# A change to a kernel

A Trainium2 kernel in raw Bass. Each change is traced through the code before it is run; then its result is given, and at the end why.

## The inputs

From the reference program:

~~~python
kernel_name = 'mk_seq_preln_d2_jaxref_r8_2044e9'
~~~

The reference program's inputs, by name, type and shape:

~~~text
L0_attn_hidden_states: float32 [8, 256, 128]
L0_attn_W_qkv: float32 [2048, 128]
L0_attn_conv_w: float32 [2048, 1, 4]
L0_attn_W_z: float32 [1024, 128]
L0_attn_W_b: float32 [16, 128]
L0_attn_W_a: float32 [16, 128]
L0_attn_dt_bias: float32 [16]
L0_attn_A_log: float32 [16]
L0_attn_norm_weight: float32 [64]
L0_attn_W_out: float32 [128, 1024]
L0_ffn_gate_w: float32 [8, 128]
L0_ffn_gate_b: float32 [8]
L0_ffn_w1: float32 [8, 128, 176]
L0_ffn_b1: float32 [8, 176]
L0_ffn_w3: float32 [8, 128, 176]
L0_ffn_b3: float32 [8, 176]
L0_ffn_w2: float32 [8, 176, 128]
L0_ffn_b2: float32 [8, 128]
L0_ffn_sw1: float32 [128, 176]
L0_ffn_sb1: float32 [176]
L0_ffn_sw3: float32 [128, 176]
L0_ffn_sb3: float32 [176]
L0_ffn_sw2: float32 [176, 128]
L0_ffn_sb2: float32 [128]
L1_attn_ln1_g: float32 [128]
L1_attn_ln1_b: float32 [128]
L1_attn_ln2_g: float32 [128]
L1_attn_ln2_b: float32 [128]
L1_attn_Wqkv: float32 [128, 384]
L1_attn_Wo: float32 [128, 128]
L1_attn_W1: float32 [128, 512]
L1_attn_b1: float32 [512]
L1_attn_W2: float32 [512, 128]
L1_attn_b2: float32 [128]
L1_ffn_shared_up: float32 [1, 128, 512]
L1_ffn_shared_down: float32 [1, 512, 128]
L1_ffn_routed_up: float32 [8, 128, 512]
L1_ffn_routed_down: float32 [8, 512, 128]
L1_ffn_router_w: float32 [128, 8]
~~~

## The kernel

This version passes the check below. Parts that the changes do not touch are left out, as marked.

~~~python
from contextlib import ExitStack
import numpy as np
import concourse.bass as bass
from concourse import mybir
F32 = mybir.dt.float32
BF16 = mybir.dt.bfloat16
ALU = mybir.AluOpType
ACT = mybir.ActivationFunctionType
X_AXIS = mybir.AxisListType.X
XY_AXIS = mybir.AxisListType.XY
P = 128
SEQS, SEQ = 8, 256
CH = SEQ // P
PAIRS, G = SEQS // 2, 2 * CH
KH, VH, DH = 8, 16, 64
QK_TILES, V_TILES = 4, 8
MIX = 2 * QK_TILES + V_TILES
NP = MIX // 2
TAPS = 4
BATCH = 4
NB = VH // BATCH
BLOCK = 32
QUADS = P // BLOCK
HEADS = CH * VH
# ... lines 25 to 27 left out
UP0 = 14
AH, AD, AP = 16, 8, 32
AG = 4
HT1 = 4
NEG = -1e30
C_ID, C_UPTO, C_BEYOND = 0, 128, 256
# ... lines 34 to 40 left out
NORMS = ((0, G), (0, CH), (0, CH), (CH, G), (CH, G), (0, G), (0, G))
# ... lines 42 to 51 left out
PROJ_UP, PROJ_DOWN = (1, 2, 3, 5), 6
MLP_DOWN = 5
LEVEL32 = (7, 5)
# ... lines 55 to 64 stand in the diff
ARENA = 44032
AT_MIX, AT_REST = 11520, 13568
AT_PAIR = AT_MIX + UP0 * P
def constants():
# ... lines 69 to 77 left out
    for j in range(CH):
        for q, scale in enumerate((AD ** -0.5, 1.0)):
            at = (j * 2 + q) * AD
# ... lines 81 to 88 left out
        self.engine, self.sem, self.seq, self.per_seq, self.n = engine, sem, seq, per_seq, 0
# ... lines 90 to 95 left out
def program(nc, t, out):
    with ExitStack() as ctx:
# ... lines 98 to 102 left out
        ident, upto, beyond = con[:, C_ID:C_ID + P], con[:, C_UPTO:C_UPTO + P], con[:, C_BEYOND:C_BEYOND + P]
# ... lines 104 to 107 left out
        w_ba = sb("w_ba", [P, 2 * VH])
# ... lines 109 to 128 left out
        h_tok = sb("h_tok", [P, G, P])
# ... lines 130 to 135 left out
        def carve(phase, shape, at=None):
            n = int(np.prod(shape))
            if at is None:
                at = taken[phase]
# ... lines 140 to 146 left out
        at = carve(1, [HEADS, P])
# ... lines 148 to 167 left out
        mix_qk = [carve(1, [2 * QK_TILES, SEQ])]
        mix_v = carve(1, [V_TILES, SEQ])
        hT3 = carve(1, [3, SEQ])
        dm = [carve(1, [HEADS, P])]
# ... lines 172 to 180 left out
        log_decay = [sb(f"log_decay{r}", [P, CH, VH]) for r in range(2)]
        log_beta = [sb(f"log_beta{r}", [P, CH, VH]) for r in range(2)]
        ends = [sb(f"ends{r}", [P, 2, VH]) for r in range(2)]
# ... lines 184 to 186 left out
        k_tok = carve(1, [QK_TILES, P])
        v_tok = carve(1, [CH, VH, DH])
# ... lines 189 to 193 left out
        gm = [inv[:, 16 * r:16 * (r + 1), :].rearrange("p i j -> p (i j)") for r in range(2)]
# ... lines 195 to 197 left out
        hzT = w_eps[:, :, :].rearrange("p (m a) d -> p m (a d)", a=2)
# ... lines 199 to 238 left out
        ps = ctx.enter_context(nc.psum_tensor("ps", [P, 8, 512], F32))
# ... lines 240 to 259 left out
        def after(engine, name, count):
            if count > 0:
                engine.wait_ge(s[name], count)
        def stages(it):
            return 0 <= it < SEQS, 0 <= it + 1 < SEQS, 0 <= it + 2 < SEQS
        def squared(i):
            return dm[i % 2][:, 0:VH // 2, :].rearrange("p h (a d) -> p (h a) d", d=DH)
# ... lines 267 to 273 stand in the diff
            return ap.unsqueeze(1).to_broadcast([ap.shape[0], n, ap.shape[1]])
        def over_last(ap, n):
# ... lines 276 to 289 stand in the diff
            sp.dma_start(x_ln[:, :, :], tokens(t["x"], 0)).then_inc(s["ln_loaded"], 16)
            sp.dma_start(w_ba[:, :], t["w_ba"]).then_inc(s["w_a_in"], 16)
            sp.dma_start(w_mix, t["w_mix"]).then_inc(s["w_a_in"], 16)
# ... lines 293 to 295 left out
            for it in range(-2, SEQS):
# ... lines 297 to 304 left out
                if has_i:
                    sp.wait_ge(s["x_updated"], CH * (it + 1))
# ... lines 307 to 309 left out
                if it + 2 == SEQS - 1:
                    sp.wait_ge(s["mix_psum"], NP * SEQS)
                    sp.dma_start(w1, t["w1"]).then_inc(s["w1_in"], 16)
# ... lines 313 to 335 left out
        def _(pool):
            for dst, name in ((w3[:, :], "w3"), (b1[:, :], "b1"), (b3[:, :], "b3"),
                              (w2[:, :, :], "w2"), (gate_w[:, :], "gate_w")):
                pool.dma_start(dst, t[name]).then_inc(s["w_b_in"], 16)
            pool.dma_start(gate_b[:, :], t["gate_b"].partition_broadcast(P)).then_inc(s["w_b_in"], 16)
# ... lines 341 to 344 left out
            pool.dma_start(w2r[0:H1R, 0:E:2, :], t["w2r"][0:H1R, 0:E // 2, :]).then_inc(s["w_b_in"], 16)
            pool.dma_start(w2r[DH:DH + H1R, 1:E:2, :], t["w2r"][DH:DH + H1R, 0:E // 2, :]).then_inc(s["w_b_in"], 16)
            pool.dma_start(w2r[0:H1R, E, :], t["w2r"][0:H1R, E // 2, :]).then_inc(s["w_b_in"], 16)
            pool.dma_start(b2[0:E + 1, :], t["b2"]).then_inc(s["w_b_in"], 16)
# ... lines 349 to 363 left out
            def masked_decays(n, k):
                c, b = k // NB, k % NB
                if k == 0:
                    pool.wait_ge(s["logdec_ready"], n + 1)
                    after(pool, "uc_ready", n)
                if k == 2:
# ... lines 370 to 377 stand in the diff
                hs = slice(BATCH * b, BATCH * (b + 1))
                pool.tensor_tensor(w_eps[:, hs, :], eps[:, hs, :], over_last(ends[i % 2][:, 1, hs], DH), ALU.mult)\
                    .then_inc(s["we_ready"], 1)
# ... lines 381 to 383 left out
            def inverse_root(i, k):
                lo, hi = NORMS[k]
                pool.wait_ge(s["ln_var"], i * N_LN + k + 1)
                pool.tensor_tensor(rstd[:, lo:hi], var_eps[:, lo:hi], half_power[:, lo:hi], ALU.pow)\
# ... lines 388 to 409 left out
            def pair_layers(it, more):
# ... lines 411 to 419 left out
                pool.tensor_tensor(x2[:, :, :], x2[:, :, :], h_tok[:, :, :], ALU.add).then_inc(s["h_pool"], 1)
# ... lines 421 to 428 left out
        def _(act):
# ... lines 430 to 441 left out
            act.wait_ge(s["alog_split"], 2)
            act.activation(exp_a[:, :, :], exp_a[:, :, :], ACT.Exp).then_inc(s["setup_act"], 1)
            act.wait_ge(s["setup_pool"], 3)
# ... lines 445 to 451 stand in the diff
                act.activation(exp_out[:, :, :], exp_in[:, :, :], ACT.Exp).then_inc(s["exp_done"], 1)
            def decay_matrix(n, k):
                c, b = k // NB, k % NB
                if b == 0:
                    after(act, "o_psum", 4 * (n - 2) + 2 * (c + 1))
# ... lines 457 to 471 stand in the diff
                if p == 0:
                    after(act, "qs_psum", 2 * (f - 1))
                if p == QK_TILES:
                    after(act, "vtok_psum", 4 * f)
                for j in range(2):
                    m = 2 * p + j
                    act.activation(conv_tile(f, m), ps[:, PAIR_BANK[p], j * SEQ:(j + 1) * SEQ], ACT.Copy,
                                   scale=conv_w[:, m, TAPS - 1:TAPS]).then_inc(s["seeded"], 1)
            def silu(f, p):
                act.wait_ge(s["conv_done"], NP * f + p + 1)
                if p < QK_TILES:
                    both = mix_qk[f % 2][:, 2 * p:2 * p + 2, :]
                else:
                    both = mix_v[:, 2 * p - 2 * QK_TILES:2 * p - 2 * QK_TILES + 2, :]
                act.activation(both, both, ACT.Silu).then_inc(s["qk_silu" if p < QK_TILES else "v_silu"], 1)
# ... lines 487 to 498 stand in the diff
                act.wait_ge(s["at_ready"], CH * NB * n + NB * (c + 1))
                after(act, "b32_psum", 2 * n)
                after(act, "um_blocks", QUADS * n)
                for q in range(QUADS):
                    r = slice(BLOCK * q, BLOCK * (q + 1))
                    act.activation(atc[r, hs, :], at[r, hs, r], ACT.Copy).then_inc(s["atc_ready"], 1)
            def solved32(n, c):
                act.wait_ge(s["a32_psum"], 2 * n + c + 1)
                after(act, "b32_psum", 2 * n)
                act.wait_ge(s["sum_psum"], CH * NB * (n + 1))
# ... lines 509 to 514 left out
            def unit_blocks(n, q):
# ... lines 516 to 518 left out
                act.activation(um[r, :, r], uc[r, :, :], ACT.Copy, scale=-1.0).then_inc(s["um_blocks"], 1)
            def merged32(n, c):
# ... lines 521 to 527 left out
                act.activation(um[0:32, hs, 32:64], src[0:32], ACT.Copy, scale=-1.0).then_inc(s["u32_ready"], 1)
# ... lines 529 to 534 left out
            def merged64(n, c, g):
                hs = slice(VH * c + 8 * g, VH * c + 8 * (g + 1))
                act.wait_ge(s["b64_psum"], 4 * n + 2 * c + g + 1)
                act.activation(um[0:64, hs, 64:128], ps[0:64, MERGE64[2 * c + g], :].rearrange("p (h d) -> p h d", d=DH), ACT.Copy)\
                    .then_inc(s["u64_ready"], 1)
            def solutions(i, c):
                if c == 0:
                    after(act, "o_psum", 4 * i)
                else:
                    act.wait_ge(s["o_psum"], 4 * i + 2)
                    act.wait_ge(s["we_ready"], NB * (i + 1))
# ... lines 546 to 555 left out
            def end_state(i):
                act.wait_ge(s["s_psum"], i + 1)
                after(act, "qs_psum", 2 * i)
                act.activation(state[:, :, :], ps[:, 6, :].rearrange("p (a b) -> p a b", b=P), ACT.Copy)\
                    .then_inc(s["s_ready"], 1)
            def squares(i, c):
                act.wait_ge(s["hz_ready"], 4 * i + 2 * (c + 1))
                after(act, "o_var", CH * i + c)
                act.activation(squared(i), hz_slot(i, c), ACT.Square).then_inc(s["hz_sq"], 1)
            def turned_heads(i, c, j):
                act.wait_ge(s["hzT_psum"], 4 * i + 2 * c + j + 1)
                if c == 0:
# ... lines 568 to 574 stand in the diff
                act.activation(hT0, ps[:, FIRST_TURN[i > 0], :], ACT.Copy).then_inc(s["hT_ready"], 1)
            def gate_of_tile(p, k):
                act.wait_ge(s["up_psum"], p * UP0 + k + 1)
                act.activation(gate3[k % 3], ps[:, up_bank(p, k) + 1, :], ACT.Identity, bias=b3[:, UP_ORDER[k]:UP_ORDER[k] + 1])\
                    .then_inc(s["gate_done"], 1)
            def hidden_tiles_of(p, k):
                act.wait_ge(s["prod_ready"], p * UP0 + k + 1)
                act.activation(hid0[:, UP_ORDER[k] - 1:UP_ORDER[k] + 1, :], prod[prod_of(p, k)], ACT.Silu)\
                    .then_inc(s["hid_ready"], 1)
            def router(p, k):
                act.wait_ge(s["shift_ready"], p * N_RT + k + 1)
                act.activation(rexp[:, :, :], logit[:, :, :], ACT.Exp).then_inc(s["rexp_done"], 1)
            for it in range(-2, SEQS):
# ... lines 588 to 661 left out
                if it == SEQS - 2:
                    turned_first(0)
                    act.wait_ge(s["w_b_in"], 16 * 10)
# ... lines 665 to 716 left out
            def pair_layers(it, more):
                def transpose_out(k, gb=None):
                    act.wait_ge(s["hT_psum"], it * N_HT + k + 1)
                    src = ps[:, 7, :]
                    if gb is None:
                        act.activation(hT_m, src, ACT.Copy).then_inc(s["hT_ready"], 1)
                    else:
                        act.activation(hT, src, ACT.Identity, bias=ln_gb[:, 2 * gb + 1:2 * gb + 2],
                                       scale=ln_gb[:, 2 * gb:2 * gb + 1]).then_inc(s["hT_ready"], 1)
# ... lines 726 to 760 left out
                def probabilities(u):
                    if u >= 2:
                        act.wait_ge(s["av_psum"], it * UNITS + u - 1)
                    for j in range(4):
                        act.wait_ge(s["st_psum"], (it * UNITS + u) * 4 + j + 1)
                        act.activation(probsT[u % 2][:, j, :], ps[:, 4 + j, :], ACT.Exp).then_inc(s["probs_ready"], 1)
# ... lines 767 to 777 left out
                act.activation(a_outT, ps[:, 4, :], ACT.Copy).then_inc(s["aoT_ready"], 1)
# ... lines 779 to 797 left out
        def _(pe):
# ... lines 799 to 803 left out
            for bank in LEVEL32:
                for h in range(BATCH):
                    pe.transpose(ps[:, bank, h * P:(h + 1) * P], ident, ident)
# ... lines 807 to 821 stand in the diff
                if has_f:
# ... lines 823 to 831 stand in the diff
                    pe.wait_ge(s["z_done"], 4 * n + j + 1)
                elif has_i:
                    pe.wait_ge(s["hz_ready"], 4 * i + 3 + j)
                pe.matmul(ps[:, (7, 5)[j], :], hT3[:, n % 3, c * P:(c + 1) * P], w_z[:, 512 * j:512 * (j + 1)],
                          start=True, stop=True).then_inc(s["z_psum"], 1)
            def project(f, p, n, has_n):
                if p >= 5:
                    pe.wait_ge(s["conv_done"], NP * f + p - 1)
                elif not has_n:
                    pe.wait_ge(s["exp_in_ready"], f + 1)
                elif p < 2:
                    pe.wait_ge(s["dm_ready"], CH * NB * n + p + 7)
                elif p == 2:
                    pe.wait_ge(s["pt_ready"], CH * NB * (n + 1))
                else:
                    pe.wait_ge(s["vtok_ready"], 4 * (n + 1))
                for j in range(2):
                    m = 2 * p + j
                    mm = pe.matmul(ps[:, PAIR_BANK[p], j * SEQ:(j + 1) * SEQ], w_mix[:, m * P:(m + 1) * P], hT3[:, f % 3, :],
                                   start=True, stop=True)
                mm.then_inc(s["mix_psum"], 1)
            def decay_sums(n, k):
                if k < 2:
                    pe.wait_ge(s["conv_done"], NP * n + k + 1)
                else:
                    pe.wait_ge(s["dm_ready"], CH * NB * n + k - 1)
                pe.matmul(ps[:, k % 2, :].rearrange("p (h n) -> p h n", h=BATCH), causal_bf[:, 0, :],
                          over_heads(ident_bf[:, :], BATCH), start=True, stop=False, skip_group_check=True)
                pe.wait_ge(s["gm_ready"], CH * NB * n + k + 1)
                pe.matmul(ps[:, k % 2, :], beyond, gm[k % NB], start=False, stop=True, skip_group_check=True)\
                    .then_inc(s["sum_psum"], 1)
            def key_products(n, k):
                c, b = k // NB, k % NB
# ... lines 865 to 879 stand in the diff
                if c == 0 and j == 0:
                    pe.wait_ge(s["v_silu"], (NP - QK_TILES) * (n + 1))
                    pe.wait_ge(s["gam_ready"], n + 1)
                    if has_f:
                        pe.wait_ge(s["exp_in_ready"], f + 1)
                elif c == 0:
                    pe.wait_ge(s["pt_ready"], CH * NB * (n + 1))
                elif j == 0:
                    pe.wait_ge(s["ktok_ready"], n + 1)
# ... lines 889 to 900 stand in the diff
                    pe.wait_ge(s["tt_ready"], n + 1)
                pe.wait_ge(s["z_done"], 4 * n + 3 + c)
                for h in range(VH):
                    v = VH * c + h
                    o = slice(BLOCK * h, BLOCK * (h + 1))
                    pe.matmul(ps[32:64, LEVEL32[c], o], at[0:32, v, 32:64], tt[0:32, v, 0:32], start=True, stop=True)
                    mm = pe.matmul(ps[96:128, LEVEL32[c], o], at[64:96, v, 96:128], tt[64:96, v, 0:32], start=True, stop=True)
# ... lines 908 to 927 left out
            def solve64(i, n, g, has_i):
                if g == 0 and has_i:
                    pe.wait_ge(s["x_updated"], CH * i + 1)
# ... lines 931 to 943 left out
            def merge64(n, g):
                pe.wait_ge(s["x64_ready"], 4 * n + 4)
                if g == 1:
                    pe.wait_ge(s["u64_ready"], 4 * n + 1)
                for h in range(8):
                    mm = merge_head64(n, 1, g, h)
                mm.then_inc(s["b64_psum"], 1)
            def solve(i, c, g):
# ... lines 952 to 960 stand in the diff
                        pe.wait_ge(s["qs_done"], 2 * i + 1)
                for h in range(8):
                    v = 8 * g + h
                    mm = pe.matmul(ps[:, 5 + g, h * DH:(h + 1) * DH], um[:, VH * c + v, :], v_tok[:, c, v, :],
# ... lines 965 to 977 left out
            def end_state(i):
                pe.wait_ge(s["ktok_ready"], i + 1)
                pe.wait_ge(s["we_ready"], NB * (i + 1))
# ... lines 981 to 986 left out
            def from_state(i, first, banks, frees, done):
                for free, count in frees:
                    pe.wait_ge(s[free], count)
                for m in range(QK_TILES):
                    for g in range(2):
                        r = DH * g
                        mm = pe.matmul(ps[:, banks[g], m * P:(m + 1) * P], mix_qk[i % 2][r:r + DH, first + m, P:2 * P],
# ... lines 994 to 1015 stand in the diff
                pe.wait_ge(s["hzT_ready"], 4 * i + 2 * (c + 1))
                if c == 1 and has_n:
                    pe.wait_ge(s["u64_ready"], 4 * (i + 2))
                if c == 1:
                    pe.wait_ge(s["hz_ready"], 4 * i + 3)
                for m in range(V_TILES):
                    mm = pe.matmul(ps[:, 6 + c, 0:P], hzT[:, m, :], w_out[:, m, :], start=(m == 0), stop=(m == V_TILES - 1))
                mm.then_inc(s["y_psum"], 1)
            def turn_first(i):
                pe.wait_ge(s["h_ready"], i * N_LN + 1)
                if i == 0:
                    pe.wait_ge(s["dm_ready"], CH * NB * SEQS)
                for c in range(G):
                    mm = pe.transpose(ps[:, FIRST_TURN[i > 0], c * P:(c + 1) * P], h_tok[:, c, :], ident)
                mm.then_inc(s["hT_psum"], 1)
            def route_first(p):
                pe.wait_ge(s["w_b_in"], 16 * 10)
# ... lines 1033 to 1040 stand in the diff
                mm.then_inc(s["lg_psum"], 1)
            def up_tile(p, k):
                if p == 0 and k >= 2:
                    pe.wait_ge(s["prod_ready"], k - 1)
                elif p > 0 and k >= 3:
                    pe.wait_ge(s["prod_ready"], p * UP0 + k - 2)
# ... lines 1047 to 1052 left out
            for it in range(-2, SEQS):
# ... lines 1054 to 1068 left out
                if has_n:
                    decay_sums(n, 7)
                    key_products(n, 6)
# ... lines 1072 to 1082 stand in the diff
                    v_tokens(n, f, 0, 1, has_f)
                if has_i:
                    outputs(i, 0, 0)
# ... lines 1086 to 1091 stand in the diff
                if has_i:
                    pe.wait_ge(s["s_ready"], i + 1)
                    from_state(i, QK_TILES, (7, 5), (("hz_ready", 4 * i + 1), ("hz_ready", 4 * i + 2)), "ks_psum")
# ... lines 1095 to 1097 left out
                if has_f:
                    project(f, 1, n, has_n)
# ... lines 1100 to 1107 left out
                if has_f:
                    project(f, 2, n, has_n)
# ... lines 1110 to 1112 left out
                if has_f:
                    project(f, 3, n, has_n)
                if has_i:
                    outputs(i, 1, 1)
# ... lines 1117 to 1127 stand in the diff
                    project_out(i, n, 0, has_n)
                if has_n:
                    for c in range(CH):
# ... lines 1131 to 1140 left out
                if has_f:
                    decay_sums(f, 0)
                    project(f, 5, n, has_n)
# ... lines 1144 to 1150 stand in the diff
                    project(f, 6, n, has_n)
# ... lines 1152 to 1157 stand in the diff
                if has_n:
                    merge64(n, 0)
                if it == SEQS - 2:
# ... lines 1161 to 1169 left out
                    key_products(f, 2)
                    decay_sums(f, 3)
                if it == SEQS - 1:
# ... lines 1173 to 1180 stand in the diff
                    up_tile(0, 12)
            project_out(SEQS - 1, SEQS, 1, False)
            up_tile(0, 13)
            def pair_layers(it, more):
                def turn_tokens(k, src, ln):
                    pe.wait_ge(s["h_ready"], it * N_LN + ln + 1)
                    for c in range(G):
                        mm = pe.transpose(ps[:, 7, c * P:(c + 1) * P], src[:, c, :], ident)
                    mm.then_inc(s["hT_psum"], 1)
                    pe.wait_ge(s["hT_ready"], it * N_HT + k + 1)
# ... lines 1191 to 1194 left out
                if it > 0:
                    route_first(it)
                    for k in range(UP0):
                        up_tile(it, k)
                else:
                    pe.wait_ge(s["x_updated"], CH * SEQS)
                pe.wait_ge(s["rw_ready"], it * N_RT + 1)
                for c in range(G):
                    mm = pe.transpose(ps[0:E + 1, 6, c * P:(c + 1) * P], rw[:, c, :], ident)
                mm.then_inc(s["rwT_psum"], 1)
                pe.wait_ge(s["prod_ready"], it * UP0 + UP0 - 2)
                for c in range(G):
                    cs = slice(c * P, (c + 1) * P)
                    if c == 3:
                        pe.wait_ge(s["merged"], it * G + 1)
                    for e in range(E):
                        if c == 0 and e % 2 == 0:
                            pe.wait_ge(s["hid_ready"], it * UP0 // 2 + 3 + e // 2)
                        o = ps[:, DOWN0[c] + e % 2, (e // 2) * P:(e // 2 + 1) * P]
                        pe.matmul(o, hid0[:, e, cs], w2[:, e, :], start=True, stop=False)
                        pe.matmul(o, hid0[:, E + e // 2, cs], w2r[:, e, :], start=False, stop=True)
                    if c == 0:
                        pe.wait_ge(s["hid_ready"], (it + 1) * UP0 // 2)
# ... lines 1218 to 1223 left out
                    pe.matmul(o, rwT[:, cs], b2[:, :], start=False, stop=True).then_inc(s["down_psum"], 1)
# ... lines 1225 to 1416 left out
        def _(dve):
            dve.wait_ge(s["consts_in"], 16)
            dve.tensor_copy(ident_bf[:, :], ident).then_inc(s["setup_dve"], 1)
            dve.tensor_copy(causal_bf[:, :, :], over_heads(con[:, C_CAUSAL:C_CAUSAL + P], AG)).then_inc(s["setup_dve"], 1)
# ... lines 1421 to 1428 left out
            def norm_before(me, src, chunks, prefix):
                lo, hi = chunks
# ... lines 1431 to 1437 left out
                dve.tensor_scalar(var_eps[:, lo:hi], mv[:, lo:hi, 1], 1e-5, None, ALU.add).then_inc(s[prefix + "ln_var"], 1)
            def norm_after(me, src, dst, chunks, prefix, count):
                dve.wait_ge(s[prefix + "ln_rstd"], count)
                for c in range(*chunks):
                    ins = dve.tensor_scalar(dst[:, c, :], src[:, c, :], mv[:, c, 0:1], rstd[:, c:c + 1],
# ... lines 1443 to 1445 left out
                ins.then_inc(s[prefix + "h_ready"], 1)
# ... lines 1447 to 1453 left out
            def convolve(me, f, p):
                dve.wait_ge(s["seeded"], f * MIX + 2 * p + 2)
                for sh in range(1, TAPS):
                    if sh > 1:
                        me.settle()
                    for j in range(2):
                        m = 2 * p + j
                        ins = dve.scalar_tensor_tensor(
                            conv_tile(f, m)[:, sh:SEQ], ps[:, PAIR_BANK[p], j * SEQ:(j + 1) * SEQ - sh],
                            conv_w[:, m, TAPS - 1 - sh:TAPS - sh], conv_tile(f, m)[:, sh:SEQ], ALU.mult, ALU.add)
                        if sh < TAPS - 1:
                            me.did(ins)
                ins.then_inc(s["conv_done"], 1)
# ... lines 1467 to 1473 stand in the diff
                dve.scalar_tensor_tensor(exp_in[:, :, :], pre[:, :, :], -1.0, pre[:, :, :], ALU.mult, ALU.min)\
                    .then_inc(s["exp_in_ready"], 1)
            def log_decays(me, i, part):
                u = exp_out[:, :, :]
                ld = log_decay[i % 2][:, :, :]
# ... lines 1479 to 1493 left out
                if part == 2:
# ... lines 1495 to 1500 left out
                    after(dve, "gm_ready", CH * NB * (i - 1))
                    after(dve, "gam_psum", i - 1)
                    after(dve, "dm_ready", CH * NB * (i - 1))
                    me.did(dve.tensor_scalar(log_beta[i % 2][:, :, :], sp_p[:, :, 0:VH], -1.0, None, ALU.mult))
                    me.did(dve.tensor_tensor(ld, sp_p[:, :, VH:2 * VH], over_heads(exp_a[:, 0, :], CH), ALU.mult))
                    me.settle()
                    me.did(dve.tensor_scalar(ld, ld, 1e4, -1.0, ALU.min, ALU.mult))
                    me.settle()
                    me.did(dve.tensor_tensor(ld, ld, over_heads(exp_a[:, 1, :], CH), ALU.mult))
# ... lines 1510 to 1523 stand in the diff
                if first == 0:
                    dve.wait_ge(s["atc_ready"], 2 * QUADS * (n + 1))
                    assert me.n == 0
                    me.did(dve.transpose(inv, atc[:, :, :].rearrange("p b i -> p i b")))
                for j in range(max(first, 1), last):
# ... lines 1529 to 1531 left out
                    me.did(dve.tensor_tensor(tmp, inv[:, j + 1:BLOCK, j:j + 1].to_broadcast([P, rows, j]),
# ... lines 1533 to 1558 left out
            def sum_squares(me, i, c):
# ... lines 1560 to 1562 left out
                dve.tensor_scalar(ssq[:, :], ssq[:, :], 1.0 / DH, 1e-6, ALU.mult, ALU.add).then_inc(s["o_var"], 1)
# ... lines 1564 to 1567 left out
            def residual(i, c):
# ... lines 1569 to 1572 left out
                dve.tensor_tensor(x_res[:, c, :], ps[:, 6 + c, 0:P], x_in[:, c, :], ALU.add)\
                    .then_inc(s["x_updated"], 1)
# ... lines 1575 to 1596 left out
            def route(me, it, k, with_bias):
# ... lines 1598 to 1636 left out
                dve.tensor_tensor(chosen_weights, score[:, :, :], is2[:, :, :], ALU.mult).then_inc(s["rw_ready"], 1)
            def product_of_tile(p, k):
                dve.wait_ge(s["gate_done"], p * UP0 + k + 1)
                if k % 2 == 0 and k >= (4 if p > 0 else 2):
                    dve.wait_ge(s["hid_ready"], p * UP0 // 2 + k // 2 - (1 if p > 0 else 0))
                dve.scalar_tensor_tensor(prod[prod_of(p, k)][:, k % 2, :], ps[:, up_bank(p, k), :],
                                         b1[:, UP_ORDER[k]:UP_ORDER[k] + 1], gate3[k % 3], ALU.add, ALU.mult)\
                    .then_inc(s["prod_ready"], 1)
            me = Steps(dve, s["first_step"], 0, 0)
            for it in range(-2, SEQS):
# ... lines 1647 to 1724 left out
                if it == SEQS - 2:
                    first_norm(me, 0, 0)
                    first_norm(me, 0, 1)
                    dve.wait_ge(s["w_b_in"], 16 * 10)
# ... lines 1729 to 1738 left out
            def pair_layers(it, more):
                me = me2
                def accumulate(p, e, bank):
# ... lines 1742 to 1749 left out
                    for c in range(G):
                        ins = dve.scalar_tensor_tensor(x_m[:, c, :], ps[:, bank, c * P:(c + 1) * P],
# ... lines 1752 to 1754 left out
                    ins.then_inc(s["mdown_used"], 1)
# ... lines 1756 to 1766 left out
                for half in range(2):
# ... lines 1768 to 1771 left out
                    for e in range(E):
                        for c in chunks:
                            me.settle(0 if e == E - 1 and c == chunks[-1] else CH - 1)
                            o = ps[:, DOWN0[c] + e % 2, (e // 2) * P:(e // 2 + 1) * P]
                            ins = dve.scalar_tensor_tensor(x2[:, c, :], o, rw[:, c, e:e + 1], x2[:, c, :], ALU.mult, ALU.add)
                            if e < E - 1:
                                me.did(ins)
                            else:
                                ins.then_inc(s["merged"], 1)
# ... lines 1781 to 1788 left out
                for c in range(G):
                    dve.wait_ge(s["vaug_ready"], it * G + c + 1)
                    qk = ps[:, c, 0:2 * P].rearrange("p (q h d) -> p q h d", q=2, d=AD)
# ... lines 1792 to 1804 left out
                for u in range(UNITS):
# ... lines 1806 to 1809 left out
                    heads = qk_tok[:, sq * CH + c, 0, AG * g0:AG * (g0 + n), AD].rearrange("p (g j) -> p j g", j=4)
                    dve.tensor_reduce(heads, sc, X_AXIS, ALU.max, negate=True).then_inc(s["max_ready"], 1)
# ... lines 1812 to 1818 left out
                for c in range(G):
# ... lines 1820 to 1823 left out
                    ins = dve.tensor_tensor(a_out[:, c, :, :], av[:, :, 0:AD], over_last(a_den[:, c, :], AD), ALU.mult)
                    if c < G - 1:
                        me.did(ins)
                ins.then_inc(s["aout_ready"], 1)
# ... lines 1828 to 1917 left out
~~~

## The check

Each version is built for the chip and then run in the instruction-level simulator with its race detector on. The run must end, and the outputs must be finite and agree with the reference within bounds. A version can fail by a data race, a semaphore race, a deadlock, NaN or inf, wrong values, a read of memory that it has not written, or a refusal by the build. The simulator fills memory that was never written with NaN and refuses most reads of bytes that still belong to an earlier tile.

## Change 1, to the kernel above

~~~diff
--- before.py
+++ after.py
@@ -55,10 +55,12 @@
 LEVEL64 = (6, 7, 5, 6)
 MERGE64 = (7, 5, 6, 7)
 INV_STEPS = 2 * BLOCK - 2
-PAIR_BANK = (0, 1, 2, 4, 3, 4, 3, 4)
-KK_BANK = (2, 4)
+PAIR_BANK = (0, 1, 3, 4, 2, 4, 2, 4)
+KK_BANKS = ((3, 4), (5, 6))
+HT_BANKS = ((6, 6), (7, 2))
+V_BANKS = (2, 4)
 BA_AT = 256
-FIRST_TURN, FIRST_LOGITS = (0, 7), (4, 6)
+FIRST_TURN, FIRST_LOGITS = (0, 7), (2, 6)
 UP_ORDER = (*range(E, E + 4), *range(E), E + 4, E + 5)
 AHEAD = 1
 DOWN0 = (4, 0, 2, 4)
@@ -267,7 +269,7 @@
         def hz_slot(i, c):
             return hz[:, (CH * i + c) % 3, :, :]
         def up_bank(p, k):
-            return 2 * (k % (3 if p > 0 else 2))
+            return 2 * (k % 3) if p > 0 else 3 * (k % 2)
         def prod_of(p, k):
             return (k // 2) % 2 if p > 0 else 0
         def over_heads(ap, n):
@@ -276,14 +278,16 @@
             return ap.unsqueeze(2).to_broadcast([ap.shape[0], ap.shape[1], n])
         def over_last3(ap, n):
             return ap.unsqueeze(3).to_broadcast([ap.shape[0], ap.shape[1], ap.shape[2], n])
+        def batch_of(ap, b):
+            return ap.rearrange("p (g x a) -> p g x a", g=2, a=2)[:, :, b, :]
+        def batch_rows(ap, c, b):
+            return ap[:, VH * c:VH * (c + 1), :].rearrange("p (g x a) n -> p g x a n", g=2, a=2)[:, :, b, :, :]
         def tokens(dram, seq):
             return dram[bass.ds(seq, 1), :, :].rearrange("a (c p) d -> p (a c) d", p=P)
         def pair(dram, i):
             return dram[bass.ds(2 * i, 2), :, :].rearrange("a (c p) d -> p (a c) d", p=P)
         def conv_tile(f, m):
             return mix_qk[f % 2][:, m, :] if m < 2 * QK_TILES else mix_v[:, m - 2 * QK_TILES, :]
-        def khead(k):
-            return k % QK_TILES, DH * (k // QK_TILES)
         @block.sync
         def _(sp):
             sp.dma_start(con[:, :], t["consts"]).then_inc(s["consts_in"], 16)
@@ -370,8 +374,9 @@
                     after(pool, "b32_psum", 2 * n)
                 if k >= NB:
                     pool.wait_ge(s["sum_psum"], CH * NB * n + k - NB + 1)
-                pool.tensor_tensor(gm[k % NB].rearrange("p (h n) -> p h n", h=BATCH), over_heads(upto, BATCH),
-                                   over_last(log_decay[n % 2][:, c, BATCH * b:BATCH * (b + 1)], P), ALU.mult)\
+                pool.tensor_tensor(gm[k % NB].rearrange("p (g a n) -> p g a n", g=2, a=2),
+                                   upto.unsqueeze(1).unsqueeze(1).to_broadcast([P, 2, 2, P]),
+                                   over_last3(batch_of(log_decay[n % 2][:, c, :], b), P), ALU.mult)\
                     .then_inc(s["gm_ready"], 1)
             def weighted(i, b):
                 pool.wait_ge(s["e_ready"], 4 * i + b // 2 + 1)
@@ -445,7 +450,7 @@
             def turned_norm(f):
                 act.wait_ge(s["d_hT_psum"], f + 1)
                 after(act, "z_psum", 4 * (f - 2))
-                act.activation(hT3[:, f % 3, :], ps[:, 3, 0:SEQ], ACT.Copy).then_inc(s["d_hT_ready"], 1)
+                act.activation(hT3[:, f % 3, :], ps[:, 2, 0:SEQ], ACT.Copy).then_inc(s["d_hT_ready"], 1)
             def exponentials(f):
                 act.wait_ge(s["exp_in_ready"], f + 1)
                 after(act, "logdec_ready", f)
@@ -457,15 +462,15 @@
                     after(act, "o_var", CH * (n - 1))
                 act.wait_ge(s["sum_psum"], CH * NB * n + k + 1)
                 for h in range(BATCH):
-                    v = BATCH * b + h
-                    ins = act.activation(dm[n % 2][:, BATCH * k + h, :], ps[:, k % 2, h * P:(h + 1) * P], ACT.Exp,
+                    v = (VH // 2) * (h // 2) + 2 * b + h % 2
+                    ins = act.activation(dm[n % 2][:, VH * c + v, :], ps[:, k % 2, h * P:(h + 1) * P], ACT.Exp,
                                          bias=log_beta[n % 2][:, c, v:v + 1])
                 ins.then_inc(s["dm_ready"], 1)
             def chunk_ends(n):
                 act.wait_ge(s["gam_psum"], n + 1)
                 after(act, "qs_done", 2 * (n - 1))
                 after(act, "we_ready", NB * (n - 1))
-                act.activation(ends[n % 2][:, :, :], ps[:, 3, 0:2 * VH].rearrange("p (a h) -> p a h", a=2), ACT.Exp)\
+                act.activation(ends[n % 2][:, :, :], ps[:, 2, 0:2 * VH].rearrange("p (a h) -> p a h", a=2), ACT.Exp)\
                     .then_inc(s["gam_ready"], 1)
             def seed(f, p):
                 act.wait_ge(s["mix_psum"], NP * f + p + 1)
@@ -487,12 +492,12 @@
             def v_tokens(n, c, j):
                 act.wait_ge(s["vtok_psum"], 4 * n + 2 * c + j + 1)
                 after(act, "e_psum", 4 * (n - 1) + 2 * (c + 1))
-                act.activation(v_tok[:, c, 8 * j:8 * (j + 1), :], ps[:, 3 + j, :].rearrange("p (a b) -> p a b", b=DH),
+                act.activation(v_tok[:, c, 8 * j:8 * (j + 1), :], ps[:, V_BANKS[j], :].rearrange("p (a b) -> p a b", b=DH),
                                ACT.Copy).then_inc(s["vtok_ready"], 1)
             def k_tokens(n):
                 act.wait_ge(s["ktok_psum"], n + 1)
                 after(act, "s_psum", n)
-                act.activation(k_tok[:, :, :], ps[:, 3, :].rearrange("p (a b) -> p a b", b=P), ACT.Copy)\
+                act.activation(k_tok[:, :, :], ps[:, 2, :].rearrange("p (a b) -> p a b", b=P), ACT.Copy)\
                     .then_inc(s["ktok_ready"], 1)
             def diagonal_blocks(n, c):
                 hs = slice(VH * c, VH * (c + 1))
@@ -568,7 +573,7 @@
                     act.wait_ge(s["r_ready"], 2 * (i + 1))
                 else:
                     act.wait_ge(s["y_psum"], CH * i + 1)
-                act.activation(hzT[:, 4 * j:4 * (j + 1), :], ps[:, (6 if c == 0 else 5 + j), :].rearrange("p (a b) -> p a b", b=P),
+                act.activation(hzT[:, 4 * j:4 * (j + 1), :], ps[:, HT_BANKS[c][j], :].rearrange("p (a b) -> p a b", b=P),
                                ACT.Copy).then_inc(s["hzT_ready"], 1)
             def turned_first(i):
                 act.wait_ge(s["hT_psum"], i * N_HT + 1)
@@ -807,15 +812,16 @@
             def turn_norm(f):
                 pe.wait_ge(s["d_h_ready"], f + 1)
                 after(pe, "conv_done", NP * f - 1)
+                after(pe, "hzT_ready", 4 * (f - 2))
                 for c in range(CH):
-                    mm = pe.transpose(ps[:, 3, c * P:(c + 1) * P], h_tok[:, c, :], ident)
+                    mm = pe.transpose(ps[:, 2, c * P:(c + 1) * P], h_tok[:, c, :], ident)
                 mm.then_inc(s["d_hT_psum"], 1)
             def beta_decay(n, f, has_n):
                 pe.wait_ge(s["d_hT_ready"], f + 1)
                 if has_n:
                     pe.wait_ge(s["gam_ready"], n + 1)
                 for c in range(CH):
-                    mm = pe.matmul(ps[:, 3, BA_AT + 32 * c:BA_AT + 32 * (c + 1)], hT3[:, f % 3, c * P:(c + 1) * P], w_ba[:, :],
+                    mm = pe.matmul(ps[:, 2, BA_AT + 32 * c:BA_AT + 32 * (c + 1)], hT3[:, f % 3, c * P:(c + 1) * P], w_ba[:, :],
                                    start=True, stop=True)
                 mm.then_inc(s["ba_psum"], 1)
             def chunk_ends(n, f, has_f):
@@ -823,9 +829,10 @@
                     pe.wait_ge(s["d_hT_ready"], f + 1)
                 pe.wait_ge(s["logdec_ready"], n + 1)
                 after(pe, "conv_done", NP * (n + 1))
-                pe.matmul(ps[:, 3, 0:VH], upto, log_decay[n % 2][:, 1, :], start=True, stop=True)
-                pe.matmul(ps[:, 3, VH:2 * VH], beyond, log_decay[n % 2][:, 0, :], start=True, stop=False)
-                pe.matmul(ps[:, 3, VH:2 * VH], ident, log_beta[n % 2][:, 0, :], start=False, stop=True)\
+                after(pe, "hzT_ready", 4 * (n - 1))
+                pe.matmul(ps[:, 2, 0:VH], upto, log_decay[n % 2][:, 1, :], start=True, stop=True)
+                pe.matmul(ps[:, 2, VH:2 * VH], beyond, log_decay[n % 2][:, 0, :], start=True, stop=False)
+                pe.matmul(ps[:, 2, VH:2 * VH], ident, log_beta[n % 2][:, 0, :], start=False, stop=True)\
                     .then_inc(s["gam_psum"], 1)
             def gate(i, n, c, j, has_i):
                 if c == 1:
@@ -865,15 +872,15 @@
                 cs = slice(c * P, (c + 1) * P)
                 if k == 0:
                     pe.wait_ge(s["qk_silu"], QK_TILES * (n + 1))
-                    pe.wait_ge(s["conv_done"], NP * n + 3)
+                    pe.wait_ge(s["conv_done"], NP * (n + 1))
                 elif k == 1:
-                    pe.wait_ge(s["conv_done"], NP * (n + 1))
+                    after(pe, "u64_ready", 4 * n)
                 else:
                     pe.wait_ge(s["pt_ready"], CH * NB * n + k - 1)
                 for g in range(2):
-                    m, r = khead(2 * b + g)
-                    mm = pe.matmul(ps[:, KK_BANK[k % 2], 2 * P * g:2 * P * (g + 1)].rearrange("p (q n) -> p q n", q=2),
-                                   mix_qk[n % 2][r:r + DH, QK_TILES + m, cs], mix_qk[n % 2][r:r + DH, m::QK_TILES, cs],
+                    r = DH * g
+                    mm = pe.matmul(ps[:, KK_BANKS[k % 2][g], 0:2 * P].rearrange("p (q n) -> p q n", q=2),
+                                   mix_qk[n % 2][r:r + DH, QK_TILES + b, cs], mix_qk[n % 2][r:r + DH, b::QK_TILES, cs],
                                    start=True, stop=True)
                 mm.then_inc(s["kk_psum"], 1)
             def v_tokens(n, f, c, j, has_f):
@@ -889,12 +896,12 @@
                 else:
                     pe.wait_ge(s["vtok_ready"], 4 * n + 2)
                 for m in range(4):
-                    mm = pe.transpose(ps[:, 3 + j, m * P:(m + 1) * P], mix_v[:, 4 * j + m, c * P:(c + 1) * P], ident)
+                    mm = pe.transpose(ps[:, V_BANKS[j], m * P:(m + 1) * P], mix_v[:, 4 * j + m, c * P:(c + 1) * P], ident)
                 mm.then_inc(s["vtok_psum"], 1)
             def k_tokens(n):
                 pe.wait_ge(s["vtok_ready"], 4 * n + 1)
                 for m in range(QK_TILES):
-                    mm = pe.transpose(ps[:, 3, m * P:(m + 1) * P], mix_qk[n % 2][:, QK_TILES + m, 0:P], ident)
+                    mm = pe.transpose(ps[:, 2, m * P:(m + 1) * P], mix_qk[n % 2][:, QK_TILES + m, 0:P], ident)
                 mm.then_inc(s["ktok_psum"], 1)
             def solve32(i, n, c, has_i):
                 if c == 0:
@@ -952,9 +959,8 @@
                 if c == 0 and g == 0:
                     pe.wait_ge(s["u64_ready"], 4 * (i + 1))
                     pe.wait_ge(s["vtok_ready"], 4 * (i + 1))
-                    after(pe, "hzT_ready", 4 * i - 1)
-                if c == 0 and g == 1:
-                    after(pe, "hzT_ready", 4 * i)
+                    if i + 1 < SEQS:
+                        pe.wait_ge(s["pt_ready"], CH * NB * (i + 2))
                 if c == 1:
                     pe.wait_ge(s["r_ready"], 2 * (i + 1))
                     if g == 1:
@@ -994,22 +1000,24 @@
                                        state[r:r + DH, m, :], start=True, stop=True)
                         if m == QK_TILES - 1:
                             mm.then_inc(s[done], 1)
-            def turn_heads(i, n, c, j, has_n):
+            def turn_heads(i, n, c, j, has_n, has_f):
                 if j == 0:
                     pe.wait_ge(s["hn_ready"], CH * i + c + 1)
                 if c == 0 and j == 0:
                     pe.wait_ge(s["e_ready"], 4 * (i + 1))
                 elif c == 0:
                     pe.wait_ge(s["hzT_ready"], 4 * i + 1)
-                elif has_n:
-                    pe.wait_ge(s["u64_ready"], 4 * n + 2 + j)
                 elif j == 0:
                     pe.wait_ge(s["hz_ready"], 4 * (i + 1))
-                else:
-                    pe.wait_ge(s["x_updated"], CH * i + 1)
+                    if has_n:
+                        pe.wait_ge(s["u64_ready"], 4 * (n + 1))
+                elif has_f:
+                    pe.wait_ge(s["conv_done"], NP * (n + 2))
+                elif has_n:
+                    pe.wait_ge(s["vtok_ready"], 4 * (n + 1))
                 for m in range(4):
                     at_m = 8 * j + 2 * m
-                    mm = pe.transpose(ps[:, (6 if c == 0 else 5 + j), m * P:(m + 1) * P],
+                    mm = pe.transpose(ps[:, HT_BANKS[c][j], m * P:(m + 1) * P],
                                       hz_slot(i, c)[:, at_m:at_m + 2, :].rearrange("p a b -> p (a b)"), ident)
                 mm.then_inc(s["hzT_psum"], 1)
             def project_out(i, n, c, has_n):
@@ -1033,8 +1041,7 @@
                 pe.wait_ge(s["w1_in"], 16)
                 pe.wait_ge(s["hT_ready"], p * N_HT + 1)
                 if p == 0:
-                    pe.wait_ge(s["vtok_ready"], 4 * SEQS)
-                    pe.wait_ge(s["ktok_ready"], SEQS)
+                    pe.wait_ge(s["hzT_ready"], 4 * (SEQS - 1))
                 for c in range(G):
                     mm = pe.matmul(ps[:, FIRST_LOGITS[p > 0], E * c:E * (c + 1)], hT0[:, c * P:(c + 1) * P], gate_w[:, :],
                                    start=True, stop=True)
@@ -1072,11 +1079,10 @@
                     key_products(n, 7)
                 if has_i and i > 0:
                     project_out(i - 1, n, 1, has_n)
+                if has_f:
+                    project(f, 0, n, has_n)
                 if has_i:
                     solve(i, 0, 0)
-                if has_f:
-                    project(f, 0, n, has_n)
-                if has_i:
                     solve(i, 0, 1)
                 if has_n:
                     v_tokens(n, f, 0, 0, has_f)
@@ -1086,6 +1092,7 @@
                     outputs(i, 0, 1)
                     end_state(i)
                 if it == SEQS - 1:
+                    route_first(0)
                     up_tile(0, 5)
                 if has_n:
                     k_tokens(n)
@@ -1117,11 +1124,11 @@
                 if has_f:
                     project(f, 4, n, has_n)
                 if has_i:
-                    turn_heads(i, n, 0, 0, has_n)
+                    turn_heads(i, n, 0, 0, has_n, has_f)
                 if it == SEQS - 1:
                     up_tile(0, 8)
                 if has_i:
-                    turn_heads(i, n, 0, 1, has_n)
+                    turn_heads(i, n, 0, 1, has_n, has_f)
                 if it == SEQS - 1:
                     up_tile(0, 9)
                 if has_i:
@@ -1144,7 +1151,10 @@
                 if has_n:
                     solve_and_merge64(n, 0)
                 if it == SEQS - 2:
-                    route_first(0)
+                    pe.wait_ge(s["w1_in"], 16)
+                    pe.wait_ge(s["w_b_in"], 16 * 10)
+                    pe.wait_ge(s["hT_ready"], 1)
+                    pe.wait_ge(s["pt_ready"], CH * NB * SEQS)
                     up_tile(0, 0)
                 if has_f:
                     decay_sums(f, 1)
@@ -1152,6 +1162,7 @@
                 if has_n:
                     solve_and_merge64(n, 1)
                 if it == SEQS - 2:
+                    pe.wait_ge(s["vtok_ready"], 4 * SEQS)
                     up_tile(0, 1)
                 if has_f:
                     project(f, 7, n, has_n)
@@ -1173,8 +1184,8 @@
                     up_tile(0, 10)
                     up_tile(0, 11)
                 if has_i:
-                    turn_heads(i, n, 1, 0, has_n)
-                    turn_heads(i, n, 1, 1, has_n)
+                    turn_heads(i, n, 1, 0, has_n, has_f)
+                    turn_heads(i, n, 1, 1, has_n, has_f)
                 if it == SEQS - 2:
                     up_tile(0, 4)
                 if it == SEQS - 1:
@@ -1467,7 +1478,7 @@
             def exponents(me, i):
                 dve.wait_ge(s["ba_psum"], i + 1)
                 after(dve, "exp_done", i)
-                ba = ps[:, 3, BA_AT:BA_AT + CH * 2 * VH].rearrange("p (c n) -> p c n", c=CH)
+                ba = ps[:, 2, BA_AT:BA_AT + CH * 2 * VH].rearrange("p (c n) -> p c n", c=CH)
                 me.did(dve.tensor_scalar(pre[:, :, 0:VH], ba[:, :, 0:VH], -1.0, None, ALU.mult))
                 me.did(dve.tensor_tensor(pre[:, :, VH:2 * VH], ba[:, :, VH:2 * VH], over_heads(dt_bias[:, :], CH), ALU.add))
                 me.settle()
@@ -1510,14 +1521,15 @@
                     me.settle()
                     dve.tensor_scalar(ld, ld, -200.0, None, ALU.max).then_inc(s["logdec_ready"], 1)
             def products(me, n, k):
-                heads = slice(BATCH * k, BATCH * (k + 1))
+                c, b = k // NB, k % NB
                 dve.wait_ge(s["kk_psum"], CH * NB * n + k + 1)
                 dve.wait_ge(s["dm_ready"], CH * NB * n + k + 1)
                 if k == 0:
                     after(dve, "a64_psum", 4 * n)
-                qk = ps[:, KK_BANK[k % 2], :].rearrange("p (k q n) -> p k q n", k=2, q=2)
-                d = dm[n % 2][:, heads, :].rearrange("p (k v) n -> p k v n", k=2)
-                dve.tensor_tensor(at[:, heads, :].rearrange("p (k v) n -> p k v n", k=2),
+                lo, hi = KK_BANKS[k % 2]
+                qk = ps[:, lo:hi + 1, 0:2 * P].rearrange("p g (q n) -> p g q n", q=2)
+                d = batch_rows(dm[n % 2], c, b)
+                dve.tensor_tensor(batch_rows(at, c, b),
                                   qk[:, :, 1:2, :].to_broadcast([P, 2, 2, P]), d, ALU.mult).then_inc(s["at_ready"], 1)
                 dve.tensor_tensor(d, qk[:, :, 0:1, :].to_broadcast([P, 2, 2, P]), d, ALU.mult).then_inc(s["pt_ready"], 1)
             def steps_of_inverse(me, n, first, last):
~~~

### Trace

1. The diff, hunk by hunk.
- Constants: `PAIR_BANK` becomes (0,1,3,4,2,4,2,4), `KK_BANKS` ((3,4),(5,6)), `HT_BANKS` ((6,6),(7,2)), `V_BANKS` (2,4); the first logits go to bank 2.
- `up_bank(0, k)` becomes 3·(k%2): banks 0/1 and 3/4.
- New helpers `batch_of`, `batch_rows`; `khead` removed.
- Pool `masked_decays`: `gm` is built from the heads of `batch_of`.
- ACT `turned_norm`, `chunk_ends`, `k_tokens`: bank 3 to 2; `v_tokens` uses `V_BANKS`; `decay_matrix` gets a new `v` and `dm` row; `turned_heads` uses `HT_BANKS`.
- PE `turn_norm`, `beta_decay`, `chunk_ends`: bank 2, new `hzT_ready` waits.
- PE `key_products`: one bank per g, partitions `DH * g`, tile b, new waits at k=0 and 1.
- PE `v_tokens`, `k_tokens`: bank 2.
- PE `solve`: two `hzT_ready` waits removed, `pt_ready` added.
- PE `turn_heads`: new banks and waits; `route_first` waits on `hzT_ready`.
- PE loop: `project(f, 0)` moves before `solve(i, 0, 0)`; `route_first(0)` moves from it=6 to it=7; explicit waits before `up_tile(0, 0)` and `up_tile(0, 1)`.
- DVE `exponents` reads bank 2; `products` reads two banks and `batch_rows`.

2. Head mapping. The old `khead(k)` puts key head kh in tile kh%4 at partitions 64·(kh//4), and value heads 2kh and 2kh+1 belong to it. New batch b, g: tile b, partitions 64g, so kh = 4g+b and v = 8g+2b+a. `batch_of` splits 16 as (g=2, x=4, a=2) and takes x=b: index 8g+2b+a. ACT has `v = 8*(h//2) + 2*b + h%2` with h = 2g+a, which matches the column order of `gm`, "(g a n)". For b=1: heads 2, 3, 10, 11 in Pool, ACT and `batch_rows`. For b=3: 6, 7, 14, 15. The row `VH * c + v` keeps `dm` and `at` in head order. `qk[:, :, 1:2, :]` is still k·k and `0:1` k·q. The values agree.

3. Operands. `ps[:, lo:hi + 1, 0:2 * P]` steps 512 between adjacent banks of one tensor along the partition, shape [128,2,2,128], one PSUM input. The Pool operands have three free dims and stay in SBUF. The Trainium skill, "PSUM — Partial Sum Buffer", states that row tiles writing one bank collide; g=0 and g=1 now write different banks. Nothing here suggests a refusal.

4. Banks 3/4, even k. k=0 waits `conv_done >= NP*(n+1)`, which covers the DVE reads of p=2, 3, 5, 7 of that sequence; ACT `seed` precedes `convolve` through `seeded`. Bank 4 also held `v_tokens` of the previous sequence: `project` p=3 waited `vtok_ready >= 4*(n+1)` and conv of p=3 followed. k≥2 waits `pt_ready >= 8n+k-1`, the reader of k−2. Afterwards `project` p=2 (bank 3) and `v_tokens(c=0, j=1)` (bank 4) wait for `pt_ready >= 8(n+1)`. These are ordered.

5. Banks 5/6, odd k. k=1 waits `u64_ready >= 4n`: for sequence n=1 all four `merged64` reads of sequence 0 (banks 7,5,6,7). Among the other readers of 5/6: `z_done` is awaited in `solve32` earlier, and `project_out(i, n, 0)` writes bank 6, read by `residual`; `solve64` g=0 waits `x_updated >= CH*i+1` before. `hzT` c=0 reads of bank 6 are awaited by `hzT_ready >= 4i+2`. Whether `merge64(n, 1)` is issued before `key_products(f, 1)` lies in lines 1161 to 1169, left out; if not, PE would deadlock. After k=7, `solve(i, 0, 0)` waits `pt_ready >= 8(i+2)`: at i=0, 16, the last `products` of n=1. The DVE position of `products(n, 7)` is left out; `project` p=2 and `v_tokens` need the same count later in the trip, and `project(f, 0)` was moved ahead. No cycle shows in the printed lines.

6. The removed waits in `solve`. `hzT_ready >= 4i-1` and `4i` guarded banks 5 and 6 from c=1 heads, which now use 7 and 2. `project_out(i-1, n, 1)` just before waits `hzT_ready >= 4(i-1)+4 = 4i` anyway. At i=7 no key products remain after sequence 7, whose `pt_ready` of 64 was awaited at it=6. Closed.

7. `turn_heads` c=1. j=0 writes bank 7 after `hz_ready >= 4(i+1)` and `u64_ready >= 4(n+1)`, the last `merged64` from bank 7. `merge64(n, 1)` must precede it, the same requirement as in step 5. The next writer of bank 7, `project_out(.., 1)`, waits `hzT_ready >= 4i+4`. j=1 writes bank 2: with has_f, `conv_done >= 8(f+1)` covers p=4 and p=6; at it=6, `vtok_ready >= 32` covers c=1 j=0, itself issued after `ktok_ready`. At it=7 neither applies, and the previous occupant is the first logits. Is their DVE read ordered? `turn_heads(7, 1, 0)` waits `hn_ready >= 16`, a count whose producer is left out, as is the place of `route` on DVE. PE also waited `prod_ready` for tiles up to k=9 by `up_tile(0, 11)`. The order cannot be confirmed from the printed lines.

8. Next writers of bank 2. `turn_norm(f)` waits `hzT_ready >= 4(f-2)`. With f = it+2 = i+2 this is 4i, the heads of sequence i−1, turned at the end of the previous trip; at f=3 it is 4. `chunk_ends(n)` waits 4(n−1) = 4i, the same count, which covers it=6 where no `turn_norm` runs. Both fit if these calls open the trip, which their `conv_done` counts (8f−1) indicate. At f=2 the count is 0 and is skipped, correctly, as no heads are turned yet. `hzT_ready` has one in-order producer.

9. `route_first(0)` at it=7 waits `hzT_ready >= 28`, the ACT read of bank 2 for sequence 6. `logit` consumers on DVE and ACT lie in lines that the diff does not move. At `it == SEQS - 2` DVE shows `first_norm` and the `w_b_in` wait, followed by lines 1729 to 1738, left out. If the DVE `route` for pair 0 waited on `lg_psum` within it=6 ahead of work that PE needs for it=7, the move would deadlock. Lines 1729 to 1738 come at the end of the loop body, and after-loop code fits there too, so the printed lines do not decide this.

10. Up tiles. `up_tile(0, 0)` uses banks 0/1; `dm_ready >= 64` came in `turn_first(0)` and `hT_ready >= 1` is kept. `up_tile(0, 1)` uses 3/4 after `pt_ready >= 64` and `vtok_ready >= 32`. Later tiles wait `prod_ready >= k-1`, and each product waited `gate_done`. At it=7 the heads use 6, 7, 2, clear of 0, 1, 3, 4. `up_tile(0, 13)` holds banks 3/4 where it formerly held 2/3. `DOWN0[0] = 4` then writes banks 4/5 after only `prod_ready >= 12`, which covers tiles 0 to 11. `hid_ready >= 3 + e//2` for e=0 is also short of tile 13. Bank 4 is the gate of tile 13, read by ACT `gate_of_tile(0, 13)`. The first down matmul, `ps[:, 4, 0:128]`, follows waits on `x_updated >= 16`, `rw_ready >= 1`, `prod_ready >= 12` and `hid_ready >= 3`. Neither of the last two covers `gate_done` 14. `rw_ready` would cover it if DVE placed `product_of_tile(0, 13)` before the last route step. In the old code tiles 12 and 13 used banks 0 to 3, so bank 4 needed no such order. The wait on 12 would be redundant if `rw_ready` came after all products. `x_updated` 16 follows `project_out(7, .., 1)`, issued before `up_tile(0, 13)`, and does not show the order either.

11. Forecast. Values and operands hold. The printed waits leave the down matmul into bank 4 unordered against the ACT read of tile 13's gate in that bank, a data race, unless unseen order closes it. The deadlocks of steps 5 and 9 would come earlier but rest on lines left out. A race is the likeliest first failure.

Verdict before the run: it fails with a data race (chance of passing: 30 in 100).

### Result

The version failed with a data race.

~~~text
PsumBankConflict: PSUM bank conflict (core 0): Activation READ(ps) and the earlier PE WRITE(ps) both use PSUM bank 4, partitions 0-31, and nothing orders them: the earlier instruction is PE instruction #3433 and engine Activation is only synchronized with PE instructions through #3428.
Prior Instruction I-7372 :  PE Matmult wait:S[hid_ready]>=3 out=[dt.float32@ps_set+2048:[[4096, 128], [1, 128]]] in=[dt.float32@w2_set:[[1152, 128], [1, 128]], dt.float32@arena_set+13312:[[44032, 128], [1, 128]]] start_tensor_calc=True stop_tensor_calc=False tile_size=(128, 128) tile_position=(0, 0) 
Current Instruction I-2270 : ACT Activation wait:S[up_psum]>=14 out=[dt.float32@arena_set+20992:[[44032, 128], [1, 512]]] in=[dt.float32@ps_set+2048:[[4096, 128], [1, 512]], dt.float32@b3_set+13:[[14, 128], [1, 1]], 1, 0] func=ActivationFunctionType.Identity  update:S[gate_done]++1
~~~

## Trying a fix

Step 10 of the trace found this fault: I-7372, waiting `hid_ready` 3, is the first down matmul into bank 4; I-2270, waiting `up_psum` 14, is the gate read of tile 13 there. PE needs `gate_done` 14 in the first pair, before its first down matmul.

~~~diff
--- before.py
+++ after.py
@@ -1215,4 +1215,6 @@
                 mm.then_inc(s["rwT_psum"], 1)
                 pe.wait_ge(s["prod_ready"], it * UP0 + UP0 - 2)
+                if it == 0:
+                    pe.wait_ge(s["gate_done"], UP0)
                 for c in range(G):
                     cs = slice(c * P, (c + 1) * P)
~~~

Count 14 includes the read of bank 4, so the down write follows it. Bank 3 is written at c=2, after `hid_ready` 7 covers product 13. No new cycle arises: PE already awaits that `hid_ready` before its first `down_psum`. The failed run got past `rw_ready`, so the deadlocks feared in steps 5 and 9 did not occur. A second fault in later left-out lines remains possible but unlikely. Chance of passing: 88 in 100.

The patched version passed the check.

The passing run bears out the cause. The patch cures it: the new wait counts exactly the gate read of the last up tile, and only in the first pair. The place where ACT calls `gate_of_tile(0, 13)` is left out; the run shows that the wait closes no cycle. It gives up the overlap of the first down matmul with that read, which the shared bank forbids; the remapping of the change stays whole. The patched version was not run on a chip.

## Why change 1 failed

Two engines on one bank and quadrant need an order, as the Trainium skill, "PSUM — Partial Sum Buffer", states: a collision raises an error and readers get wrong data. The down matmul could also overwrite gate columns 0 to 127 before they are read, so a chip could give wrong values (not run). Before the change, pair 0 kept its up tiles in banks 0 to 3, so none had to leave bank 4.

The trace in hindsight. The forecast was right, and step 10 decided it by naming both accesses. It left the order on DVE open; the message settles that `rw_ready` and `x_updated` do not cover `gate_done` 14.

Step 1 is loose in two places: `v_tokens` uses bank 2 only for j=0 and bank 4 for j=1, and `beta_decay` gets no new wait. Step 5 omits a reader of bank 6, the ACT copy in `end_state`; PE waits for it by `s_ready` before `from_state`, so its conclusion is unaffected. Steps 5, 7 and 9 rested on left-out lines. The patched version keeps those lines unchanged and passes, so the feared deadlocks over `u64_ready` and the moved `route_first(0)` do not occur, and the checker reports no race on the bank 2 logits. Step 8 has a wrong number: "their `conv_done` counts (8f−1)" fits `turn_norm` only, since `chunk_ends` waits for `NP * (n + 1)` = 8f; its conclusion is unaffected.

To carry over. When a change remaps PSUM banks of a pipelined stage, list the banks held by its last trips and check that the next phase's first writer of each bank is ordered after those trips' readers, by its own wait or through a chain of waits. Check the waits that the diff leaves untouched as well.
